# A change to a kernel

A Trainium2 kernel in Tile for eight cores. Each change is traced through the code before it is run; then its result is given, and at the end why.

## The inputs

From the reference program:

~~~python
kernel_name = 'mk_adaln_ffn_d1_seqx_r2_428bd9'
~~~

The reference program's inputs, by name, type and shape, before any split over the cores:

~~~text
x: bfloat16 [32, 128, 2048]
cond_128: bfloat16 [32, 128]
L0_cond_W0: bfloat16 [128, 128]
L0_cond_b0: bfloat16 [128]
L0_cond_W1: bfloat16 [128, 128]
L0_cond_b1: bfloat16 [128]
L0_cond_W2: bfloat16 [128, 8]
L0_cond_b2: bfloat16 [8]
L0_cond_weight: bfloat16 [8, 128, 128, 1]
L0_cond_bias_k: bfloat16 [8, 128]
L0_ffn_W_base: bfloat16 [2048, 2048]
L0_ffn_b_base: bfloat16 [2048]
L0_ffn_W_router: bfloat16 [8, 2048]
L0_ffn_b_router: bfloat16 [8]
L0_ffn_lora_A: bfloat16 [8, 2048, 16]
L0_ffn_lora_B: bfloat16 [8, 16, 2048]
~~~

## The kernel

This version passes the check below.

~~~python
import concourse.bass as bass
import concourse.tile as tile
from concourse import mybir
from concourse.libnrt import PhysicalAddress, logical_to_physical_core_id, get_dma_mask_from_physical
BF = mybir.dt.bfloat16
F32 = mybir.dt.float32
ALU = mybir.AluOpType
ACT = mybir.ActivationFunctionType
AX = mybir.AxisListType
ET = mybir.EngineType
RANKS = [list(range(8))]
S8 = ("core_a", "core_b", "hbm")
def input_shard_spec():
    return {
        "x": (S8, None, None),
        "cond_128": (S8, None),
        "L0_ffn_W_base": (None, S8),
        "L0_ffn_W_router": (None, S8),
        "L0_ffn_lora_A": (None, S8, None),
    }
def kernel(tc, ins, outs):
    nc = tc.nc
    out = outs[0]
    x = ins["x"]
    W = ins["L0_ffn_W_base"]
    NB, P, D = 4, 128, 2048
    NK = 16
    NL = 136
    DEP = mybir.DependencyInfo(mybir.DependencyClass.Sync, mybir.DependencyReason.DATA)
    from contextlib import ExitStack
    es = ExitStack()
    cst = es.enter_context(tc.sbuf_pool(name="cst", bufs=1))
    big = es.enter_context(tc.sbuf_pool(name="big", bufs=1))
    wrk = es.enter_context(tc.sbuf_pool(name="wrk", bufs=2))
    wrk1 = es.enter_context(tc.sbuf_pool(name="wrk1", bufs=1))
    pacc = es.enter_context(tc.psum_pool(name="pacc", bufs=4))
    py = es.enter_context(tc.psum_pool(name="py", bufs=2))
    pl = es.enter_context(tc.psum_pool(name="pl", bufs=1))
    ms = ExitStack()
    ms.enter_context(tc.manual_schedule())
    ident = cst.tile([P, P], BF, name="ident")
    nc.gpsimd.memset(ident[:], 0.0)
    nc.gpsimd.affine_select(out=ident[:], in_=ident[:], compare_op=ALU.not_equal, fill=1.0, base=0, pattern=[[-1, P]], channel_multiplier=1)
    condT = cst.tile([P, NB], BF, name="condT")
    w0 = cst.tile([P, P], BF, name="w0")
    b0 = cst.tile([P, 1], BF, name="b0")
    w1 = cst.tile([P, P], BF, name="w1")
    b1 = cst.tile([P, 1], BF, name="b1")
    w2 = cst.tile([P, 8], BF, name="w2")
    b2 = cst.tile([P, 8], BF, name="b2")
    bks = cst.tile([P, P], BF, name="bks")
    br = cst.tile([P, 8], BF, name="br")
    wk = cst.tile([P, 8, P], BF, name="wk")
    wr = cst.tile([8, 256], BF, name="wr")
    lb = cst.tile([P, D], BF, name="lb")
    bb = cst.tile([P, D], BF, name="bb")
    wn_all = big.tile([P, 16, 256], BF, name="wn_all")
    wn = [wn_all[:, a0:a0 + n, :] for a0, n in ((0, 2), (2, 2), (4, 4), (8, 4), (12, 4))]
    xb = [big.tile([P, D], BF, name=f"x{b}") for b in range(NB)]
    WID = (256, 256 + NL, 512, 512, 512)
    OFF = (0, 256, 512, 1024, 1536)
    send_all = big.tile([P, 2 * sum(WID)], BF, name="send_all")
    send = [send_all[:, 2 * sum(WID[:i]):2 * sum(WID[:i + 1])].rearrange("p (k c) -> p k c", k=2) for i in range(5)]
    WT = [big.tile([P, NK, w], BF, name=f"WT{i}") for i, w in enumerate(WID)]
    def load_wn(i):
        n = 128 * (2, 2, 4, 4, 4)[i]
        return nc.sync.dma_start(out=wn[i], in_=W[OFF[i]:OFF[i] + n, :].rearrange("(a p) d -> p a d", p=P))
    nc.gpsimd.dma_start(out=b1[:], in_=ins["L0_cond_b1"][:].rearrange("(p o) -> p o", o=1))
    nc.gpsimd.dma_start(out=w2[:], in_=ins["L0_cond_W2"][:, :])
    nc.gpsimd.dma_start(out=b2[:], in_=ins["L0_cond_b2"][:].rearrange("(o k) -> o k", o=1).to_broadcast([P, 8]))
    nc.sync.dma_start(out=condT[:], in_=ins["cond_128"][:, :].rearrange("b e -> e b"), allow_slow_non_contiguous=True)
    nc.scalar.dma_start(out=w0[:], in_=ins["L0_cond_W0"][:, :])
    nc.sync.dma_start(out=b0[:], in_=ins["L0_cond_b0"][:].rearrange("(p o) -> p o", o=1))
    nc.scalar.dma_start(out=w1[:], in_=ins["L0_cond_W1"][:, :])
    load_wn(0)
    nc.sync.dma_start(out=wk[:], in_=ins["L0_cond_weight"][:, :, :, :].rearrange("k o i u -> (k o i u)").rearrange("(p l i) -> p l i", p=P, l=8))
    nc.sync.dma_start(out=xb[0][:], in_=x[0, :, :])
    load_wn(1)
    bbr = cst.tile([P, D], BF, name="bbr")
    nc.sync.dma_start(out=bbr[0:1, :], in_=ins["L0_ffn_b_base"][:].rearrange("(o k) -> o k", o=1))
    cc_stack = ExitStack()
    NSLOT = 6
    st = big.tile([P, NSLOT, 7, 512], BF, name="st")
    cc = cc_stack.enter_context(tc.collective(replica_groups=RANKS, shared_outs=[t[:] for t in WT] + [st[:]], sems=5 + 20 + 16 + 2 + 5))
    nc.gpsimd.dma_start(
        out=bks[:],
        in_=ins["L0_cond_bias_k"][:, :].unsqueeze(1).to_broadcast([8, 16, P]),
    )
    nc.gpsimd.dma_start(out=wr[:], in_=ins["L0_ffn_W_router"][:, :])
    nc.gpsimd.dma_start(out=br[:], in_=ins["L0_ffn_b_router"][:].rearrange("(o k) -> o k", o=1).to_broadcast([P, 8]))
    body(tc, nc, ins, out, locals())
    ms.close()
    es.close()
def body(tc, nc, ins, out, env):
    from types import SimpleNamespace
    e = SimpleNamespace(**env)
    NB, P, D, NK, NL = e.NB, e.P, e.D, e.NK, e.NL
    cst, big, wrk, pacc, py, pl = e.cst, e.big, e.wrk, e.pacc, e.py, e.pl
    ident, wn, send, WT, xb, WID, OFF = e.ident, e.wn, e.send, e.WT, e.xb, e.WID, e.OFF
    zc = cst.tile([P, 1], F32, name="zc")
    nc.vector.memset(zc[:], 0.0)
    gd = cst.tile([P, 1], F32, name="gd")
    nc.scalar.activation(gd[:], zc[:], ACT.Gelu)
    one0 = cst.tile([P, P], BF, name="one0")
    nc.vector.memset(one0[:], 0.0)
    nc.vector.memset(one0[0:1, :], 1.0)
    ones8 = cst.tile([P, 8], F32, name="ones8")
    nc.vector.memset(ones8[:], 1.0)
    invk = cst.tile([P, 8], F32, name="invk")
    for k in range(8):
        nc.vector.memset(invk[:, k:k + 1], 1.0 / (k + 1))
    m16 = cst.tile([P, 16], F32, name="m16")
    nc.vector.tensor_reduce(out=m16[:], in_=ident[:].rearrange("p (k s) -> p s k", k=8), axis=AX.X, op=ALU.add)
    sel = cst.tile([P, 8], F32, name="sel")
    nc.vector.tensor_reduce(out=sel[:], in_=ident[:].rearrange("p (k s) -> p k s", k=8), axis=AX.X, op=ALU.add)
    def transpose_piece(i, evac):
        n = (2, 2, 4, 4, 4)[i]
        last = None
        pt = pacc.tile([P, 2, 512], BF, tag="acc", name="pt")
        for kk in range(2):
            for a in range(n):
                nc.tensor.transpose(pt[:, kk, a * P:(a + 1) * P], wn[i][:, a, kk * P:(kk + 1) * P], ident[:])
        dst = send[i][:, :, 0:n * P]
        if evac == "dve":
            last = nc.vector.tensor_copy(out=dst, in_=pt[:, :, 0:n * P])
        else:
            last = nc.scalar.copy(dst, pt[:, :, 0:n * P])
        return last
    cc_state = {}
    def held(dma, on):
        tc.add_manual_dep(dma.ins, on.ins.name, e.DEP, reason="keep the queue free for the gather")
    b0f = cst.tile([P, 1], F32, name="b0f")
    nc.vector.tensor_copy(out=b0f[:], in_=e.b0[:])
    b1f = cst.tile([P, 1], F32, name="b1f")
    nc.vector.tensor_copy(out=b1f[:], in_=e.b1[:])
    pwm = py.tile([P, P], F32, tag="py", name="pwm")
    def warm(n):
        for _ in range(n):
            nc.tensor.matmul(pwm[:], lhsT=one0[:], rhs=one0[:], start=True, stop=True)
    p1 = pl.tile([P, NB], F32, tag="lr", name="p1")
    nc.tensor.matmul(p1[:], lhsT=e.w0[:], rhs=e.condT[:], start=True, stop=True)
    h1 = cst.tile([P, NB], BF, name="h1")
    nc.scalar.activation(h1[:], p1[:], ACT.Gelu, bias=b0f[:])
    ev0 = transpose_piece(0, "dve")
    held(nc.sync.dma_start(out=xb[1][:], in_=e.x[1, :, :]), ev0)
    for kk in range(2):
        nc.sync.dma_start(
            out=send[1][:, kk, 256:384].rearrange("p (e r) -> p e r", e=8),
            in_=ins["L0_ffn_lora_A"][:, kk * P:(kk + 1) * P, :].rearrange("e p r -> p e r"),
        )
    nc.sync.dma_start(out=xb[2][:], in_=e.x[2, :, :])
    p2 = pl.tile([P, NB], F32, tag="rt", name="p2")
    nc.tensor.matmul(p2[:], lhsT=e.w1[:], rhs=h1[:], start=True, stop=True)
    h2 = cst.tile([P, NB], BF, name="h2")
    nc.scalar.activation(h2[:], p2[:], ACT.Gelu, bias=b1f[:])
    p3 = pl.tile([P, NB, 8], F32, tag="lr", name="p3")
    for b in range(NB):
        nc.tensor.matmul(p3[:, b, :], lhsT=h2[:, b:b + 1].to_broadcast([P, P]), rhs=e.w2[:], start=True, stop=True)
    warm(18)
    z = cst.tile([P, NB, 8], F32, name="z")
    nc.vector.tensor_tensor(out=z[:], in0=p3[:], in1=e.b2[:].unsqueeze(1).to_broadcast([P, NB, 8]), op=ALU.add)
    mx = cst.tile([P, NB], F32, name="mx")
    nc.vector.tensor_reduce(out=mx[:], in_=z[:], axis=AX.X, op=ALU.max)
    nc.vector.tensor_tensor(out=z[:], in0=z[:], in1=mx[:].unsqueeze(2).to_broadcast([P, NB, 8]), op=ALU.subtract)
    ex = cst.tile([P, NB, 8], F32, name="ex")
    nc.scalar.activation(ex[:], z[:], ACT.Exp)
    exs = cst.tile([P, NB, 8], F32, name="exs")
    nc.vector.tensor_tensor(out=exs[:], in0=ex[:], in1=sel[:].unsqueeze(1).to_broadcast([P, NB, 8]), op=ALU.mult)
    exo = cst.tile([P, NB], F32, name="exo")
    nc.vector.tensor_reduce(out=exo[:], in_=exs[:], axis=AX.X, op=ALU.add)
    am = cst.tile([P, NB, 16], BF, name="am")
    nc.vector.tensor_tensor(
        out=am[:], in0=exo[:].unsqueeze(2).to_broadcast([P, NB, 16]),
        in1=m16[:].unsqueeze(1).to_broadcast([P, NB, 16]), op=ALU.mult,
    )
    ssum = cst.tile([P, NB], F32, name="ssum")
    nc.vector.tensor_reduce(out=ssum[:], in_=ex[:], axis=AX.X, op=ALU.add)
    rs = cst.tile([P, NB], F32, name="rs")
    nc.vector.reciprocal(rs[:], ssum[:])
    pagg = pacc.tile([P, 8, NB, 16], F32, tag="acc", name="pagg")
    for l in range(8):
        nc.tensor.matmul(pagg[:, l, :, :].rearrange("p b s -> p (b s)"), lhsT=e.wk[:, l, :], rhs=am[:].rearrange("p b s -> p (b s)"), start=True, stop=True)
    pab = pacc.tile([P, NB, P], F32, tag="acc", name="pab")
    for b in range(NB):
        nc.tensor.matmul(pab[:, b, :], lhsT=am[:, b, 0:1].to_broadcast([P, P]), rhs=e.bks[:], start=True, stop=True)
    agg = [cst.tile([P, P], BF, name=f"agg{b}") for b in range(NB)]
    aggb = [cst.tile([P, P], BF, name=f"aggb{b}") for b in range(NB)]
    for b in range(NB):
        nc.vector.tensor_scalar(
            out=agg[b][:].rearrange("p (s l) -> p s l", l=8), in0=pagg[:, :, b, :].rearrange("p l s -> p s l"),
            scalar1=rs[:, b:b + 1], scalar2=None, op0=ALU.mult,
        )
        nc.scalar.activation(aggb[b][:], pab[:, b, :], ACT.Copy, scale=rs[:, b:b + 1])
    yT = [big.tile([P, NK, P], BF, name=f"yT{b}") for b in range(NB)]
    def y_group(b, g, act=False, pool=None):
        pk = (pool or py).tile([P, 4, P], F32, tag=("acc" if pool else "py"), name="pk")
        for q in range(4):
            k = 4 * g + q
            if act:
                nc.tensor.matmul(pk[:, q, :], lhsT=one0[:], rhs=aggb[b][:], start=True, stop=False)
            nc.tensor.matmul(pk[:, q, :], lhsT=xb[b][:, k * P:(k + 1) * P], rhs=agg[b][:], start=not act, stop=True)
        dst = yT[b][:, 4 * g:4 * g + 4, :]
        if act:
            nc.scalar.copy(dst, pk[:])
        else:
            nc.vector.tensor_tensor(out=dst, in0=pk[:], in1=aggb[b][:].unsqueeze(1).to_broadcast([P, 4, P]), op=ALU.add)
    def ys(b, at):
        return {k: (lambda g=g: y_group(b, g)) for k, g in at.items()}
    def add_residual(b, c0, c1, acc):
        return nc.vector.tensor_tensor(out=xb[b][:, c0:c1], in0=acc, in1=xb[b][:, c0:c1], op=ALU.add)
    def add_bias(b):
        nc.gpsimd.tensor_tensor(out=xb[b][:], in0=xb[b][:], in1=e.bb[:], op=ALU.add)
    def main_first(b, at={}):
        acc = pacc.tile([P, 512], F32, tag="acc", name="acc")
        for k in range(NK):
            if k in at:
                at[k]()
            nc.tensor.matmul(acc[:, 0:256], lhsT=yT[b][:, k, :], rhs=WT[0][:, k, :], start=(k == 0), stop=(k == NK - 1))
        return acc
    cc = e.cc
    def gather(i):
        inc = cc.remote_dma_broadcast_einops(
            WT[i][:].rearrange("p (r k) c -> p r (k c)", r=8),
            send[i].rearrange("p k c -> p (k c)"),
            remote_sem=cc.sems[i], repeat="R p f -> S p R f", local_sem=cc.sems[43 + i],
        )
        cc.wait_inc(cc.sems[i], inc, acquire=[WT[i][:]])
    whT = cst.tile([P, NB, P], BF, name="whT")
    def sparsemax(b, plr):
        zz = wrk.tile([P, 8], F32, name="zz")
        nc.vector.tensor_tensor(out=zz[:], in0=plr[:, 128:136], in1=e.br[:], op=ALU.add)
        so = wrk.tile([P, 8], F32, name="so")
        nc.vector.max(so[:], zz[:])
        cs = wrk.tile([P, 8], F32, name="cs")
        nc.vector.tensor_tensor_scan(cs[:], ones8[:], so[:], -1.0, ALU.mult, ALU.add)
        nc.vector.tensor_tensor(out=cs[:], in0=cs[:], in1=invk[:], op=ALU.mult)
        tau = wrk.tile([P, 1], F32, name="tau")
        nc.vector.tensor_reduce(out=tau[:], in_=cs[:], axis=AX.X, op=ALU.max)
        nc.vector.tensor_scalar(out=zz[:], in0=zz[:], scalar1=tau[:], scalar2=0.0, op0=ALU.subtract, op1=ALU.max)
        wh = wrk.tile([P, 8, 16], BF, name="wh")
        nc.vector.tensor_tensor(
            out=wh[:], in0=plr[:, 0:128].rearrange("p (e r) -> p e r", e=8),
            in1=zz[:].unsqueeze(2).to_broadcast([P, 8, 16]), op=ALU.mult,
        )
        return wh
    def wht(b, wh):
        pw = py.tile([P, P], BF, tag="py", name="pw")
        nc.tensor.transpose(pw[:], wh[:].rearrange("p e r -> p (e r)"), ident[:])
        nc.scalar.copy(whT[:, b, :], pw[:])
    def finish_first(b, acc):
        nc.tensor.matmul(acc[:, 256:512], lhsT=whT[:, b, :], rhs=e.lb[:, 256:512], start=False, stop=True)
        nc.tensor.matmul(acc[:, 0:256], lhsT=whT[:, b, :], rhs=e.lb[:, 0:256], start=True, stop=True)
        add_residual(b, 0, 512, acc[:])
    def sent(i):
        cc.wait_inc(
            cc.sems[43 + i], nc.gpsimd.remote_dma_broadcast_local_sem_inc,
            acquire_for_writing=[send[i]], block_collective=True,
        )
    HK = NK // 2
    wt1f = WT[1][:].rearrange("p k c -> p (k c)")
    tA = [
        WT[0][:].rearrange("p k c -> p (k c)").rearrange("p (k c) -> p k c", k=HK),
        wt1f[:, 0:4096].rearrange("p (k c) -> p k c", k=HK),
        WT[3][:, 0:HK, :],
        e.wn_all[:].rearrange("p a c -> p (a c)").rearrange("p (k c) -> p k c", k=HK),
    ]
    tB = [
        wt1f[:, 4096:6144].rearrange("p (k c) -> p k c", k=HK),
        e.send_all[:, 0:2048].rearrange("p (k c) -> p k c", k=HK),
        WT[4][:, 0:HK, 256:512],
        e.bbr[:].rearrange("p (k c) -> p k c", k=HK),
    ]
    def sub(dst, a, b):
        nc.vector.tensor_tensor(out=dst, in0=a, in1=b, op=ALU.subtract)
    class Cols:
        def __init__(self, o0, w, n0, n1, t, name):
            self.o0, self.w, self.t = o0, w, t
            self.b11, self.b21 = n0[:, 0:HK, :], n0[:, HK:NK, :]
            self.b12, self.b22 = n1[:, 0:HK, :], n1[:, HK:NK, :]
            self.lbd = cst.tile([P, w], BF, name="lbd" + name)
        def combine(self, i):
            t = self.t
            if i == 0:
                sub(t[0], self.b12, self.b11)
            elif i == 1:
                sub(t[1], self.b22, t[0])
            elif i == 2:
                sub(t[2], self.b22, self.b12)
            else:
                sub(t[3], self.b21, t[1])
                sub(self.lbd[:], e.lb[:, self.o0:self.o0 + self.w], e.lb[:, self.o0 + self.w:self.o0 + 2 * self.w])
    class Rows:
        def __init__(self, ba, bc):
            self.ba, self.bc = ba, bc
            self.a11, self.a12 = yT[ba][:, 0:HK, :], yT[ba][:, HK:NK, :]
            self.a21, self.a22 = yT[bc][:, 0:HK, :], yT[bc][:, HK:NK, :]
            s1, s2, s4 = [big.tile([P, HK, P], BF, name=f"s{i}{ba}") for i in (1, 2, 4)]
            self.s = [s1[:], s2[:], self.a21, s4[:]]
        def combine(self, *which):
            s = self.s
            for i in which:
                if i == 0:
                    nc.vector.tensor_tensor(out=s[0], in0=self.a21, in1=self.a22, op=ALU.add)
                else:
                    sub(s[i], *((s[0], self.a11), (self.a11, self.a21), (self.a12, s[1]))[i - 1])
    class Super:
        def __init__(self, rows, cols):
            self.r, self.c, self.w = rows, cols, cols.w
            self.bank = {}
            self.hooks = {}
        def prod(self, i, lhs, rhs, lora=None):
            w = self.w
            acc = pacc.tile([P, 512], F32, tag="acc", name="acc")
            self.bank[i] = acc[:, 0:w]
            for k in range(HK):
                for f in self.hooks.pop((i, k), ()):
                    f()
                nc.tensor.matmul(acc[:, 0:w], lhsT=lhs[:, k, :], rhs=rhs[:, k, :], start=(k == 0), stop=(lora is None and k == HK - 1))
            if lora is not None:
                nc.tensor.matmul(acc[:, 0:w], lhsT=whT[:, lora[0], :], rhs=lora[1], start=False, stop=True)
        def tmp(self, name):
            t = (e.wrk1 if name in ("t12", "t22") else wrk).tile([P, 512], F32, name=name)
            return t[:, 0:self.w]
        def cut(self, row, col):
            o0 = self.c.o0 + col * self.w
            return ((self.r.ba, self.r.bc)[row], o0, o0 + self.w)
        def xs(self, row, col):
            b, o0, o1 = self.cut(row, col)
            return xb[b][:, o0:o1]
        def lb(self, col):
            o0 = self.c.o0 + col * self.w
            return e.lb[:, o0:o0 + self.w]
        def add(self, dst, a, b):
            nc.vector.tensor_tensor(out=dst, in0=a, in1=b, op=ALU.add)
        def p1(self):
            self.prod(1, self.r.a11, self.c.b11)
            self.u = self.tmp("u")
            nc.scalar.copy(self.u, self.bank[1])
            self.t11 = self.tmp("t11")
            self.add(self.t11, self.u, self.xs(0, 0))
        def p2(self):
            self.prod(2, self.r.a12, self.c.b21, (self.r.ba, self.lb(0)))
            self.add(self.xs(0, 0), self.bank[2], self.t11)
        def p6(self):
            self.prod(6, self.r.s[1], self.c.t[1])
            self.add(self.u, self.bank[6], self.u)
            self.t12 = self.tmp("t12")
            self.add(self.t12, self.u, self.xs(0, 1))
        def p5(self):
            self.prod(5, self.r.s[0], self.c.t[0])
            self.add(self.t12, self.bank[5], self.t12)
            self.t22 = self.tmp("t22")
            self.add(self.t22, self.bank[5], self.xs(1, 1))
        def p7(self):
            self.prod(7, self.r.s[2], self.c.t[2], (self.r.bc, self.lb(1)))
            self.add(self.u, self.bank[7], self.u)
            self.add(self.xs(1, 1), self.t22, self.u)
            self.add(self.u, self.u, self.xs(1, 0))
        def p4(self):
            self.prod(4, self.r.a22, self.c.t[3], (self.r.bc, self.c.lbd[:]))
            self.add(self.xs(1, 0), self.bank[4], self.u)
        def p3(self):
            self.prod(3, self.r.s[3], self.c.b22, (self.r.ba, self.lb(1)))
            self.add(self.xs(0, 1), self.bank[3], self.t12)
    accs = {}
    whs = {}
    def main_second(b, at={}):
        acc = pacc.tile([P, 512], F32, tag="acc", name="acc")
        plr = pl.tile([P, NL], F32, tag=("lr", "rt")[b % 2], name="plr")
        for k in range(NK):
            if k in at:
                at[k]()
            nc.tensor.matmul(acc[:, 256:512], lhsT=yT[b][:, k, :], rhs=WT[1][:, k, 0:256], start=(k == 0), stop=False)
            nc.tensor.matmul(plr[:], lhsT=yT[b][:, k, :], rhs=WT[1][:, k, 256:392], start=(k == 0), stop=(k == NK - 1))
        accs[b] = acc
        whs[b] = sparsemax(b, plr)
    def first(b, at={}):
        acc = main_first(b, at)
        return add_residual(b, 0, 256, acc[:, 0:256])
    def lora_steps(b, k0, k1):
        return {k0: lambda: wht(b, whs[b]), k1: lambda: finish_first(b, accs[b])}
    def plan_of(cuts):
        plan = []
        unit = at = 0
        for cut in cuts:
            w = cut[2] - cut[1]
            plan.append((*cut, unit, at, at + w))
            at += w
            if at == 512:
                unit, at = unit + 1, 0
        return plan
    def exchange(plan, i0, i1, local):
        st = e.st
        arrive, credit = cc.sems[5:25], cc.sems[25:41]
        units = plan[-1][3] + 1
        for arm in tc.SwitchCoreId([ET.Pool, ET.SP], n=128):
            rank = arm.logical % 8
            base = arm.logical - rank
            phys0 = logical_to_physical_core_id(base)
            p0 = PhysicalAddress.from_phys(phys0)
            peers = [logical_to_physical_core_id(base + r) for r in range(1, 8)]
            bits = [bin(get_dma_mask_from_physical(ph, phys0)).count("1") for ph in peers]
            sent = 0
            for i, (b, o0, o1, u, s0, s1) in enumerate(plan):
                if not i0 <= i < i1:
                    continue
                slot = u % e.NSLOT
                if rank == 0:
                    nc.sync.dma_start(out=out[b, :, o0:o1], in_=xb[b][:, o0:o1])
                    cc.wait_inc(arrive[i], sum(bits), acquire=[st[:, slot, :, s0:s1]])
                    nc.sync.dma_start(
                        out=out[:, :, o0:o1].rearrange("(r b) t o -> b t r o", b=NB)[b, :, 1:8, :],
                        in_=st[:, slot, :, s0:s1],
                    )
                    if s1 == 512 and u + e.NSLOT < units:
                        for r in range(1, 8):
                            pa = PhysicalAddress.from_phys(peers[r - 1])
                            mask = get_dma_mask_from_physical(phys0, peers[r - 1])
                            cc.remote_sem_update(
                                credit[u], pid=pa.pnc, routing_id=pa.rid, dma_engine_mask=mask & -mask,
                                release=[st[:, slot, r - 1, :]], local_sem=local,
                            )
                            sent += 1
                else:
                    if s0 == 0 and u >= e.NSLOT:
                        cc.wait_inc(credit[u - e.NSLOT], 1, block_collective=True)
                    cc.remote_dma(
                        st[:, slot, rank - 1, s0:s1], xb[b][:, o0:o1], remote_sem=arrive[i],
                        pid=p0.pnc, routing_id=p0.rid,
                        dma_engine_mask=get_dma_mask_from_physical(peers[rank - 1], phys0),
                        local_sem=local,
                    )
                    sent += bits[rank - 1]
            if sent and local is not None:
                cc.wait_inc(local, sent, block_collective=True)
    gather(0)
    ev1 = transpose_piece(1, "act")
    pwr = pl.tile([P, 2, 8], BF, tag="rt", name="pwr")
    for kk in range(2):
        nc.tensor.transpose(pwr[:, kk, :], e.wr[:, kk * P:(kk + 1) * P], ident[0:8, 0:8])
    nc.scalar.copy(send[1][:, :, 384:392], pwr[:])
    y_group(0, 0)
    y_group(0, 1, True)
    y_group(0, 2, False, pacc)
    y_group(0, 3, True, pacc)
    for q in range(4):
        pb = (pacc, py)[q % 2].tile([P, 512], F32, tag=("acc", "py")[q % 2], name="pb")
        nc.tensor.matmul(pb[:], lhsT=one0[0:1, :], rhs=e.bbr[0:1, q * 512:(q + 1) * 512], start=True, stop=True)
        nc.scalar.copy(e.bb[:, q * 512:(q + 1) * 512], pb[:])
    r0 = first(0, ys(1, {10: 0, 13: 1}))
    held(nc.sync.dma_start(out=xb[3][:], in_=e.x[3, :, :]), r0)
    for i in range(2, 5):
        e.load_wn(i)
    nc.sync.dma_start(out=e.lb[:], in_=ins["L0_ffn_lora_B"][:, :, :].rearrange("e r o -> (e r) o"))
    gather(1)
    add_bias(0)
    first(1, {**ys(1, {0: 2, 4: 3}), **ys(2, {10: 0, 13: 1})})
    add_bias(1)
    first(2, ys(2, {0: 2, 4: 3}))
    add_bias(2)
    r01, r23 = Rows(0, 1), Rows(2, 3)
    cA = Cols(512, 512, WT[2][:], WT[3][:], tA, "A")
    cB = Cols(1536, 256, WT[4][:, :, 0:256], WT[4][:, :, 256:512], tB, "B")
    main_second(0)
    r01.combine(0, 1, 3)
    y_group(3, 0)
    transpose_piece(2, "act")
    gather(2)
    y_group(3, 1)
    transpose_piece(3, "dve")
    gather(3)
    y_group(3, 2)
    transpose_piece(4, "act")
    add_bias(3)
    first(3, ys(3, {2: 3}))
    main_second(1, lora_steps(0, 2, 8))
    r23.combine(0, 1)
    main_second(2, lora_steps(1, 11, 15))
    A01, A23, B01, B23 = Super(r01, cA), Super(r23, cA), Super(r01, cB), Super(r23, cB)
    plan = plan_of(
        [(b, 0, 512) for b in range(NB)]
        + [A01.cut(0, 0), A23.cut(0, 0), A01.cut(1, 1), A01.cut(1, 0), A01.cut(0, 1)]
        + [A23.cut(1, 1), A23.cut(1, 0), A23.cut(0, 1)]
        + [t.cut(*rc) for t in (B01, B23) for rc in ((0, 0), (1, 1), (1, 0), (0, 1))]
    )
    for i in range(3):
        sent(i)
    exchange(plan, 0, 2, None)
    gather(4)
    cA.combine(0)
    main_second(3, lora_steps(2, 11, 15))
    r23.combine(3)
    steps3 = lora_steps(3, 5, 7)
    A01.hooks = {(1, k): [f] for k, f in steps3.items()}
    A01.p1()
    r01.combine(2)
    A23.p1()
    A01.p2()
    cA.combine(1)
    A23.p2()
    cA.combine(2)
    cA.combine(3)
    A01.p6()
    A01.p5()
    A01.p7()
    r23.combine(2)
    A01.p4()
    A01.p3()
    cB.combine(0)
    A23.p6()
    cB.combine(1)
    A23.p5()
    A23.p7()
    cB.combine(2)
    A23.p4()
    cB.combine(3)
    A23.p3()
    for t in (B01, B23):
        t.p1()
        t.p6()
        t.p2()
        t.p5()
        t.p7()
        t.p4()
        t.p3()
    exchange(plan, 2, len(plan), cc.sems[42])
    for i in (3, 4):
        sent(i)
    e.cc_stack.close()
~~~

## The check

Each version is built for the chip and then run in the instruction-level simulator with its race detector on. The run must end, and the outputs must be finite and agree with the reference within bounds. A version can fail by a data race, a semaphore race, a deadlock, NaN or inf, wrong values, a read of memory that it has not written, or a refusal by the build. The simulator fills memory that was never written with NaN and refuses most reads of bytes that still belong to an earlier tile. Tile gives a tile its slot at its first write; tiles of one tag take their slots in the order in which the code first writes them, while other ready work may be reordered; a deadlock over slots is found when the kernel is built. The race detector takes semaphore waits and drains, with what follows from them, as order. Queue order serves between TensorE's matmuls and transposes, except in the row-tile case below; on another engine it does not order a compute instruction's write after an earlier compute instruction's read, whatever the distance. It also counts as data races, when nothing orders them, two engines on one PSUM bank and 32-partition quadrant, reads included; two matmuls from different row tiles of one tiling mode into one bank and quadrant; and two Pool instructions in which different Q7 cores both read or both write the same 16 partitions, the cores being counted from each operand's start partition. A wait on an engine's compute instruction covers its earlier compute instructions. Most reads of SBUF or PSUM bytes last written under another tensor's name are refused, padding included.

## Change 1, to the kernel above

~~~diff
--- before.py
+++ after.py
@@ -81,7 +81,7 @@
     cc_stack = ExitStack()
     NSLOT = 6
     st = big.tile([P, NSLOT, 7, 512], BF, name="st")
-    cc = cc_stack.enter_context(tc.collective(replica_groups=RANKS, shared_outs=[t[:] for t in WT] + [st[:]], sems=5 + 20 + 16 + 2 + 5))
+    cc = cc_stack.enter_context(tc.collective(replica_groups=RANKS, shared_outs=[t[:] for t in WT] + [st[:]], sems=42))
     nc.gpsimd.dma_start(
         out=bks[:],
         in_=ins["L0_cond_bias_k"][:, :].unsqueeze(1).to_broadcast([8, 16, P]),
@@ -222,7 +222,7 @@
         inc = cc.remote_dma_broadcast_einops(
             WT[i][:].rearrange("p (r k) c -> p r (k c)", r=8),
             send[i].rearrange("p k c -> p (k c)"),
-            remote_sem=cc.sems[i], repeat="R p f -> S p R f", local_sem=cc.sems[43 + i],
+            remote_sem=cc.sems[i], repeat="R p f -> S p R f", local_sem=cc.sems[27 + i],
         )
         cc.wait_inc(cc.sems[i], inc, acquire=[WT[i][:]])
     whT = cst.tile([P, NB, P], BF, name="whT")
@@ -253,7 +253,7 @@
         add_residual(b, 0, 512, acc[:])
     def sent(i):
         cc.wait_inc(
-            cc.sems[43 + i], nc.gpsimd.remote_dma_broadcast_local_sem_inc,
+            cc.sems[27 + i], nc.gpsimd.remote_dma_broadcast_local_sem_inc,
             acquire_for_writing=[send[i]], block_collective=True,
         )
     HK = NK // 2
@@ -344,11 +344,11 @@
         def p6(self):
             self.prod(6, self.r.s[1], self.c.t[1])
             self.add(self.u, self.bank[6], self.u)
-            self.t12 = self.tmp("t12")
-            self.add(self.t12, self.u, self.xs(0, 1))
+            self.add(self.t12, self.t12, self.u)
         def p5(self):
             self.prod(5, self.r.s[0], self.c.t[0])
-            self.add(self.t12, self.bank[5], self.t12)
+            self.t12 = self.tmp("t12")
+            self.add(self.t12, self.bank[5], self.xs(0, 1))
             self.t22 = self.tmp("t22")
             self.add(self.t22, self.bank[5], self.xs(1, 1))
         def p7(self):
@@ -391,7 +391,7 @@
         return plan
     def exchange(plan, i0, i1, local):
         st = e.st
-        arrive, credit = cc.sems[5:25], cc.sems[25:41]
+        arrive, credit = cc.sems[5:25], cc.sems[32:42]
         units = plan[-1][3] + 1
         for arm in tc.SwitchCoreId([ET.Pool, ET.SP], n=128):
             rank = arm.logical % 8
@@ -400,7 +400,16 @@
             p0 = PhysicalAddress.from_phys(phys0)
             peers = [logical_to_physical_core_id(base + r) for r in range(1, 8)]
             bits = [bin(get_dma_mask_from_physical(ph, phys0)).count("1") for ph in peers]
-            sent = 0
+            sent = 0 if rank == 0 else i0 * bits[rank - 1]
+            def give(v):
+                for r in range(1, 8):
+                    pa = PhysicalAddress.from_phys(peers[r - 1])
+                    mask = get_dma_mask_from_physical(phys0, peers[r - 1])
+                    cc.remote_sem_update(
+                        credit[v], pid=pa.pnc, routing_id=pa.rid, dma_engine_mask=mask & -mask,
+                        release=[st[:, v % e.NSLOT, r - 1, :]], local_sem=local,
+                    )
+                return 7
             for i, (b, o0, o1, u, s0, s1) in enumerate(plan):
                 if not i0 <= i < i1:
                     continue
@@ -412,15 +421,10 @@
                         out=out[:, :, o0:o1].rearrange("(r b) t o -> b t r o", b=NB)[b, :, 1:8, :],
                         in_=st[:, slot, :, s0:s1],
                     )
-                    if s1 == 512 and u + e.NSLOT < units:
-                        for r in range(1, 8):
-                            pa = PhysicalAddress.from_phys(peers[r - 1])
-                            mask = get_dma_mask_from_physical(phys0, peers[r - 1])
-                            cc.remote_sem_update(
-                                credit[u], pid=pa.pnc, routing_id=pa.rid, dma_engine_mask=mask & -mask,
-                                release=[st[:, slot, r - 1, :]], local_sem=local,
-                            )
-                            sent += 1
+                    if i0:
+                        for v in (range(u + 1) if i == i0 else [u]):
+                            if s1 == 512 and v + e.NSLOT < units:
+                                sent += give(v)
                 else:
                     if s0 == 0 and u >= e.NSLOT:
                         cc.wait_inc(credit[u - e.NSLOT], 1, block_collective=True)
@@ -431,7 +435,7 @@
                         local_sem=local,
                     )
                     sent += bits[rank - 1]
-            if sent and local is not None:
+            if i1 == len(plan):
                 cc.wait_inc(local, sent, block_collective=True)
     gather(0)
     ev1 = transpose_piece(1, "act")
@@ -461,8 +465,8 @@
     r01, r23 = Rows(0, 1), Rows(2, 3)
     cA = Cols(512, 512, WT[2][:], WT[3][:], tA, "A")
     cB = Cols(1536, 256, WT[4][:, :, 0:256], WT[4][:, :, 256:512], tB, "B")
+    r01.combine(0, 1, 3)
     main_second(0)
-    r01.combine(0, 1, 3)
     y_group(3, 0)
     transpose_piece(2, "act")
     gather(2)
@@ -471,11 +475,10 @@
     gather(3)
     y_group(3, 2)
     transpose_piece(4, "act")
+    first(3, ys(3, {2: 3}))
     add_bias(3)
-    first(3, ys(3, {2: 3}))
     main_second(1, lora_steps(0, 2, 8))
     r23.combine(0, 1)
-    main_second(2, lora_steps(1, 11, 15))
     A01, A23, B01, B23 = Super(r01, cA), Super(r23, cA), Super(r01, cB), Super(r23, cB)
     plan = plan_of(
         [(b, 0, 512) for b in range(NB)]
@@ -483,15 +486,16 @@
         + [A23.cut(1, 1), A23.cut(1, 0), A23.cut(0, 1)]
         + [t.cut(*rc) for t in (B01, B23) for rc in ((0, 0), (1, 1), (1, 0), (0, 1))]
     )
+    exchange(plan, 0, 1, cc.sems[26])
+    gather(4)
     for i in range(3):
         sent(i)
-    exchange(plan, 0, 2, None)
-    gather(4)
+    main_second(2, lora_steps(1, 11, 15))
     cA.combine(0)
     main_second(3, lora_steps(2, 11, 15))
     r23.combine(3)
-    steps3 = lora_steps(3, 5, 7)
-    A01.hooks = {(1, k): [f] for k, f in steps3.items()}
+    steps3 = lora_steps(3, 1, 5)
+    A23.hooks = {(1, k): [f] for k, f in steps3.items()}
     A01.p1()
     r01.combine(2)
     A23.p1()
@@ -500,16 +504,16 @@
     A23.p2()
     cA.combine(2)
     cA.combine(3)
+    A01.p5()
     A01.p6()
-    A01.p5()
     A01.p7()
     r23.combine(2)
     A01.p4()
     A01.p3()
     cB.combine(0)
+    A23.p5()
+    cB.combine(1)
     A23.p6()
-    cB.combine(1)
-    A23.p5()
     A23.p7()
     cB.combine(2)
     A23.p4()
@@ -517,13 +521,13 @@
     A23.p3()
     for t in (B01, B23):
         t.p1()
+        t.p5()
+        t.p2()
         t.p6()
-        t.p2()
-        t.p5()
         t.p7()
         t.p4()
         t.p3()
-    exchange(plan, 2, len(plan), cc.sems[42])
+    exchange(plan, 1, len(plan), cc.sems[26])
     for i in (3, 4):
         sent(i)
     e.cc_stack.close()
~~~

### Trace

1. The hunks in order.
 - `sems=48` becomes 42.
 - The gather and `sent` local semaphores move from 43+i to 27+i.
 - `p6` adds into an existing `t12`, and `p5` now creates `t12` (pool `wrk1`, one slot).
 - `credit` becomes `cc.sems[32:42]`.
 - `sent` starts at `i0 * bits[rank - 1]` on ranks 1 to 7, and `give(v)` is new.
 - Credits go out only when `i0` is nonzero, and the local wait only when `i1 == len(plan)`.
 - `r01.combine(0, 1, 3)` moves above `main_second(0)` (buffers s1, s2, s4).
 - `add_bias(3)` moves below `first(3)`.
 - `main_second(2)` moves below the first exchange, gather(4) and the three `sent` calls.
 - The lora hooks of block 3 move from A01.p1 to A23.p1 (tag acc, whT, xb[3]).
 - p5 and p6 swap places in A01, A23, B01 and B23.
 - The exchange splits at 1 instead of 2, both parts with semaphore 26.

2. Semaphore ranges. Gathers use 0..4 and `arrive = cc.sems[5:25]` uses 5..24. Index 25 is idle, 26 is local, 27..31 belong to the broadcasts, and credits use 32..41. The last index is 41, so 42 suffice and no two uses overlap.

3. Are 20 arrivals and 10 credits enough? The plan has 4 cuts of 512, 8 A cuts of 512 and 8 B cuts of 256, which is 20 entries. Units are 4 + 8 + 4 = 16. A credit exists when `v + e.NSLOT < units`, that is v = 0..9, ten of them. Both slices fit exactly.

4. Credits by hand on rank 0. In the first exchange i = 0, u = 0, and `if i0:` is false, so none is given. In the second, i = 1 equals i0 and u = 1: `range(u + 1)` gives v = 0 and 1. At i = 2, `[u]` gives 2; at i = 9 it gives 9; from u = 10 on, v + 6 is at least 16 and nothing is sent. The B units 12 to 15 fail the same test, so each of 0..9 is given once to each peer. A peer waits on `credit[u - e.NSLOT]` for u = 6..15 at `s0 == 0`, also once each and for 1. The counts match.

5. Can credit 0 be sent before slot 0 has been read out? The output DMA of slot 0 stands in the first exchange and `give(0)` in the second. `release=[st[:, v % e.NSLOT, r - 1, :]]` names the bytes that this DMA reads, and the tracking of accesses orders the update after it. The slot index uses v, not the loop's u, so 0 releases slot 0 and 1 releases slot 1. Closed by that `release`.

6. Local counts. A peer sends one DMA in the first exchange and 19 in the second, with `bits` increments each. `sent` in the second starts at 1 * bits and ends at 20 * bits, the sum of all increments on semaphore 26. Rank 0 starts at 0 and adds 7 ten times, giving 70 for its 70 updates. Could a partial set of increments satisfy the wait? There is one wait, for the full total, so none can. The first exchange has no wait, but its source xb[0][:, 0:512] has no later writer, so nothing depends on an early one.

7. Is the first exchange's source complete? `main_second(1, lora_steps(0, 2, 8))` runs `finish_first(0)` at k = 8, before the exchange; `add_bias(0)` is far earlier. Entry 1 needs `finish_first(1)`, which `main_second(2)` runs at k = 15; entry 1 is now in the second exchange, after it.

8. Could the earlier exchange deadlock with gather(4)? Rank 0 waits for arrive[0]. Each peer sends it before issuing gather(4) and needs only gathers 0 and 1 for the data. Nothing in the first exchange waits on a credit. `sent(0..2)` waits for broadcasts issued before it. No cycle forms. send[4] is filled by `transpose_piece(4, "act")` earlier.

9. `sent(2)` protects tB[1], which is `send_all[:, 0:2048]`. send[0] covers 0..511, send[1] 512..1295 and send[2] 1296..2319, so all three waits are needed. They precede `cB.combine(1)`.

10. Arithmetic of p5 and p6. p5 sets t12 = P5 + x12 and t22 = P5 + x22. p6 sets u = P1 + P6, then t12 = P5 + x12 + u. p7 adds P7 to u, so P6 must precede it. Each sequence has p5, p6, p7 in order; B has p1, p5, p2, p6, p7. p3 adds bank 3 to t12 as before. Is t12 always created before p6 reads it? Yes, in all four supers.

11. Operands. p5 needs s[0] and t[0], p6 needs s[1] and t[1]. For A23, s comes from `r23.combine(0, 1)`. For cB, `cB.combine(0)` precedes A23.p5 and combine(1) precedes A23.p6, both ahead of the B loop. tA[2] overwrites b12 in place only after combine(0) has read it. Single-slot t12: A01's last use is p3, ahead of A23.p5; the B supers follow in turn.

12. `r01.combine` earlier: yT[1] groups 2 and 3 are written in `first(1)`, at k = 0 and 4, and yT[0] is older. The call writes only s1, s2, s4. combine(2), which overwrites yT[1], stays after `main_second(1)`.

13. `add_bias(3)` lower: `y_group(3, 3)` in `first(3)` at k = 2 reads xb[3] columns 1536..2047 as the matmul operand. It now reads x without the bias, as in blocks 0 to 2. The residual write to columns 0..255 and the Pool addition overlap on tracked bytes and commute up to rounding.

14. Slots of tag acc, four: accs[3] now stays open through A01.p1 and into A23.p1, closing at k = 5. Live then are accs[3], A01 bank 1, A23 bank 1, and accs[2], whose `finish_first(2)` ran at k = 15 of `main_second(3)`. The next first write, A01 bank 2, follows with earlier banks released: no cyclic wait. Within the bank, the `start=True` product on 0:256 comes after the 256:512 accumulation has ended; the Trainium skill's PSUM page says only bits are cleared, not data.

15. whT for block 3 is written by the k = 1 hook, before its first reader at k = 5 and before A23.p7. `A23.hooks` uses key (1, k), which A23's `prod(1)` pops. xb[3]'s send, entry 3, is in the second exchange.

16. Nothing found fails. The riskiest new access is the deferred credit for slot 0 across two core switches, closed by the `release` on that slot; the count on semaphore 26 closes at 20 * bits. The forecast is a pass.

Verdict before the run: it passes the check (chance of passing: 82 in 100).

### Result

The version passed the check.

## Why change 1 passed

A near version failed with a semaphore race:

~~~text
concourse.bass_interp.WorkerRaceCondition: Worker process crashed during simulation: 3 (exit code 1), 4 (exit code 1), 6 (exit code 1), 7 (exit code 1), 8 (exit code 1)
Worker 3 raised bass_rust.SemaphoreRace: core 0 (I-1395) increments semaphore 126:collective_25_88 from 1 to 2 and is ordered neither after Pool (I-1547)'s wait for it >= 1 nor after core 0 (I-1388) (incremented it to 1), which that wait counted: on hardware it may land first and be what that wait saw instead.
(The other workers' errors are in this exception's `raised`, and on stderr.)
~~~

From that version to this one:

~~~diff
--- before.py
+++ after.py
@@ -82,5 +82,5 @@
     NSLOT = 6
     st = big.tile([P, NSLOT, 7, 512], BF, name="st")
-    cc = cc_stack.enter_context(tc.collective(replica_groups=RANKS, shared_outs=[t[:] for t in WT] + [st[:]], sems=32))
+    cc = cc_stack.enter_context(tc.collective(replica_groups=RANKS, shared_outs=[t[:] for t in WT] + [st[:]], sems=42))
     nc.gpsimd.dma_start(
         out=bks[:],
@@ -392,5 +392,5 @@
     def exchange(plan, i0, i1, local):
         st = e.st
-        arrive, credit = cc.sems[5:25], cc.sems[25]
+        arrive, credit = cc.sems[5:25], cc.sems[32:42]
         units = plan[-1][3] + 1
         for arm in tc.SwitchCoreId([ET.Pool, ET.SP], n=128):
@@ -407,5 +407,5 @@
                     mask = get_dma_mask_from_physical(phys0, peers[r - 1])
                     cc.remote_sem_update(
-                        credit, pid=pa.pnc, routing_id=pa.rid, dma_engine_mask=mask & -mask,
+                        credit[v], pid=pa.pnc, routing_id=pa.rid, dma_engine_mask=mask & -mask,
                         release=[st[:, v % e.NSLOT, r - 1, :]], local_sem=local,
                     )
@@ -428,5 +428,5 @@
                 else:
                     if s0 == 0 and u >= e.NSLOT:
-                        cc.wait_inc(credit, 1, block_collective=True)
+                        cc.wait_inc(credit[u - e.NSLOT], 1, block_collective=True)
                     cc.remote_dma(
                         st[:, slot, rank - 1, s0:s1], xb[b][:, o0:o1], remote_sem=arrive[i],
~~~

The easiest place to break was the credits. Rank 0 gives credits 0 and 1 back to back at i = 1, because `range(u + 1)` covers both, and each `remote_sem_update` to a peer is a separate increment.

`credit = cc.sems[32:42]` with `credit[v]` and `cc.wait_inc(credit[u - e.NSLOT], 1, block_collective=True)` keeps this right. Each of v = 0..9 has its own semaphore and adds one to each peer, and the peer waits on it once. No other increment can meet that wait.

The near version had one `credit = cc.sems[25]` for all ten. Its message says an increment from 1 to 2 is ordered neither after Pool's wait for >= 1 nor after the increment that the wait counted, so it "may land first". Likely the two are the credits of units 0 and 1; the message names only I-1388 and I-1395. With one shared count the peer cannot tell which slot a credit releases; the message reports that missing order and does not show that a slot was overwritten early.

The deciding rule is the detector's, stated in the message: a wait must not be meetable by an increment that is ordered neither after it nor after the increments it counted. The Trainium skill's DMA page supports it in kind: two DMAs in flight on one semaphore can fill each other's count. The one total on `cc.sems[26]`, over both parts of the exchange, stays safe because a single wait takes the whole sum.

On a chip. No chip run of this version is shown, and a pass in the simulator leaves that open.

The trace in hindsight. The forecast was right. Step 4 decided it, with step 3: credits 0 to 9 are each given once per peer and waited for once, on ten semaphores. That closes the near version's fault, though the step argues by count and does not ask whether a different increment could meet the wait; step 6 asks that of semaphore 26.

Recounted: 20 entries, 16 units, 10 credits, 70 updates on rank 0, 20 * `bits` on a peer, and `send[2]` at 1296 to 2319 all hold. The pass settles the slot order of step 14, which the build checks, and, for the simulator, the split exchange of step 8.

To carry over. When credits from another core are batched or moved, check that each waited count on a semaphore can be met by one set of increments alone, and that one credit cannot stand in for another unit's.
